# A change to a kernel

A Trainium2 kernel in raw Bass. Each change is traced through the code before it is run; then its result is given, and at the end why.

## The inputs

From the reference program:

~~~python
kernel_name = 'mk_adj_resnorm_d2_adj_r2_251bb5'
~~~

The reference program's inputs, by name, type and shape:

~~~text
x: float32 [64, 128, 256]
adj: float32 [64, 128, 128]
L0_gnn_W: float32 [256, 512]
L1_gnn_W1: float32 [512, 256]
L1_gnn_b1: float32 [512]
L1_gnn_gamma: float32 [512]
L1_gnn_beta: float32 [512]
L1_gnn_W2: float32 [256, 512]
L1_gnn_b2: float32 [256]
~~~

## The kernel

This version passes the check below.

~~~python
import concourse.bass as bass
from concourse import mybir
from contextlib import ExitStack
def gnn_hypergraph_kernel(nc: bass.Bass, x: bass.AP, adj: bass.AP, gnn_w: bass.AP, w1: bass.AP,
                          b1: bass.AP, gamma: bass.AP, beta: bass.AP, w2: bass.AP, b2: bass.AP,
                          out: bass.AP):
    fp32 = mybir.dt.float32
    fp32r = mybir.dt.float32r
    bf16 = mybir.dt.bfloat16
    ALU = mybir.AluOpType
    ACT = mybir.ActivationFunctionType
    AX = mybir.AxisListType
    GRAPHS, P, D = x.shape
    HID = w1.shape[0]
    KD = D // P
    KH = HID // P
    PAIRS = GRAPHS // 2
    EPS_DEG = 1e-6
    EPS_LN = 1e-5
    TINY = 1.17549435e-38
    STAT = D + 2
    x_d = x.rearrange("(n g) p d -> n p g d", g=2)
    adj_d = adj.rearrange("(n g) p e -> n p g e", g=2)
    out_d = out.rearrange("(n g) p d -> n p g d", g=2)
    ctx = ExitStack()
    with ctx:
        def sb(name, shape, dt=fp32):
            return ctx.enter_context(nc.sbuf_tensor(name, shape, dt))
        def sem(name):
            return ctx.enter_context(nc.semaphore(name))
        ident = sb("ident", [P, P])
        ident_bf = sb("ident_bf", [P, P], bf16)
        ones_col = sb("ones_col", [P, 2])
        ones_bf = sb("ones_bf", [P, 2], bf16)
        hid_mean = sb("hid_mean", [P, P])
        minus_half = sb("minus_half", [P, 2])
        floors = sb("floors", [P, 4])
        w0_raw = sb("w0_raw", [P, D // P, 2 * D])
        w1_raw = sb("w1_raw", [P, KH, D])
        w2_raw = sb("w2_raw", [P, D // P, HID])
        wab = [sb(f"wab_{part}", [P, KD, 2 * D], fp32r) for part in ("high", "low")]
        w1t = [sb(f"w1t_{part}", [P, KD, HID], fp32r) for part in ("high", "low")]
        w2t = sb("w2t", [P, KH, D])
        w2g = sb("w2g", [P, KH, D + 2])
        w2c = [sb(f"w2c_{part}", [P, KH, D + 2], fp32r) for part in ("high", "low")]
        b1_col = sb("b1_col", [P, KH])
        gamma_col = sb("gamma_col", [P, KH])
        beta_col = sb("beta_col", [P, KH])
        beta_wide = sb("beta_wide", [P, KH, P])
        b2_rows = sb("b2_rows", [P, D])
        b2_half = sb("b2_half", [P, D])
        beta_w2 = sb("beta_w2", [P, D])
        x_sb = sb("x_sb", [P, 2, 2, D])
        adj_sb = sb("adj_sb", [P, 2, 2, P])
        hub_sb = sb("hub_sb", [P, 2, 2, P])
        sums = sb("sums", [P, 4])
        safe = sb("safe", [P, 4])
        recips = sb("recips", [P, 4])
        dn = sb("dn", [P, 2])
        picked = sb("picked", [P, 2, P])
        edges = sb("edges", [P, 2, P], bf16)
        adj_n = sb("adj_n", [P, 2, P])
        edges_dn = sb("edges_dn", [P, 2, P])
        adj_t = sb("adj_t", [P, 2, 2, P])
        edges_dn_t = sb("edges_dn_t", [P, 2, P])
        counts = sb("counts", [P, 2])
        be = sb("be", [P, 2])
        edges_be_t = sb("edges_be_t", [P, 2, P])
        g_sb = sb("g_sb", [P, 2, 2, P])
        x_t = [sb(f"x_t_{part}", [P, 2, KD, P], fp32r) for part in ("high", "low")]
        yb_sb = sb("yb_sb", [P, 2, D])
        pre1 = sb("pre1", [P, 2, D])
        stats1 = sb("stats1", [P, 2, 6])
        mv1 = sb("mv1", [P, 2, 2])
        veps1 = sb("veps1", [P, 2])
        rstd1 = sb("rstd1", [P, 2])
        x1 = sb("x1", [P, 2, D])
        x1_b2 = sb("x1_b2", [P, 2, 2, D])
        u_t = [sb(f"u_t_{part}", [P, KD, 2, P], fp32r) for part in ("high", "low")]
        h = sb("h", [P, KH, 2, P])
        h_split = [sb(f"h_{part}", [P, KH, 2, P], fp32r) for part in ("high", "low")]
        h_sq = sb("h_sq", [P, KH, 2, P])
        h_sq2 = sb("h_sq2", [P, KH // 2, 2, P])
        h_sq1 = sb("h_sq1", [P, 2, P])
        hsum = sb("hsum", [P, 2, 2])
        mean_sq = sb("mean_sq", [P, 2])
        var_h = sb("var_h", [P, 2])
        veps_h = sb("veps_h", [P, 2])
        rstd_h = sb("rstd_h", [P, 2])
        q_sb = sb("q_sb", [P, 2, D])
        pre2 = sb("pre2", [P, 2, D])
        stats2 = sb("stats2", [P, 2, 6])
        mv2 = sb("mv2", [P, 2, 2])
        veps2 = sb("veps2", [P, 2])
        rstd2 = sb("rstd2", [P, 2])
        shift2 = sb("shift2", [P, 2])
        out_sb = sb("out_sb", [P, 2, 2, D])
        bank = [ctx.enter_context(nc.psum_tensor(f"bank{i}", [P, 512], fp32)) for i in range(8)]
        ps_adj_t = bank[0][:, 0:2 * P]
        ps_edn_t = bank[0][:, 2 * P:4 * P]
        ps_edges_t = bank[1][:, 0:P].bitcast(bf16)
        ps_counts = bank[1][:, P:P + 2]
        ps_g = bank[1][:, 2 * P:4 * P]
        ps_x_t = bank[2]
        ps_y = [bank[3], bank[4]]
        ps_u_t = bank[5]
        ps_f = bank[5]
        ps_z = [bank[6], bank[7]]
        ps_q = [bank[6], bank[7]]
        s_w_in = [sem(f"w{i}_in") for i in range(3)]
        s_vectors_in = sem("vectors_in")
        s_consts = sem("consts")
        s_rows = sem("rows_ready")
        s_w_ps = [sem(f"w{i}_turned") for i in range(3)]
        s_w_hi = [sem(f"w{i}_high_ready") for i in range(3)]
        s_w_lo = [sem(f"w{i}_low_ready") for i in range(3)]
        s_w2t = sem("w2t_ready")
        s_w2g = sem("w2g_ready")
        s_beta_ps = sem("beta_in_psum")
        s_mean_ps = sem("mean_in_psum")
        s_beta_w2 = sem("beta_w2_ready")
        s_centred = sem("w2_centred")
        s_x_in = [sem(f"x_in{i}") for i in range(2)]
        s_adj_in = [sem(f"adj_in{i}") for i in range(2)]
        s_stored = [sem(f"stored{i}") for i in range(2)]
        s_sums = sem("sums_ready")
        s_safe = sem("safe_ready")
        s_recips = sem("recips_ready")
        s_dn = sem("dn_ready")
        s_prep = sem("prep_ready")
        s_adj_ps = sem("adj_transposed")
        s_adj_t = sem("adj_t_ready")
        s_edn_t = sem("edges_dn_t_ready")
        s_counts = sem("counts_ready")
        s_be = sem("be_ready")
        s_ebe_t = sem("edges_be_t_ready")
        s_g_ps = sem("g_in_psum")
        s_g = sem("g_ready")
        s_x_ps = sem("x_transposed")
        s_x_hi = sem("x_t_high_ready")
        s_x_t = sem("x_t_ready")
        s_y_ps = sem("y_in_psum")
        s_yb = sem("yb_ready")
        s_p_ps = sem("p_in_psum")
        s_pre1 = sem("pre1_ready")
        s_stats1 = sem("stats1_ready")
        s_mv1 = sem("mv1_ready")
        s_veps1 = sem("veps1_ready")
        s_rstd1 = sem("rstd1_ready")
        s_x1 = sem("x1_ready")
        s_x1_b2 = sem("x1_b2_ready")
        s_u_ps = sem("u_in_psum")
        s_u_hi = sem("u_t_high_ready")
        s_u_t = sem("u_t_ready")
        s_z_ps = sem("z_in_psum")
        s_h = sem("h_ready")
        s_h_hi = sem("h_high_ready")
        s_h_lo = sem("h_low_ready")
        s_h_sq = sem("h_sq_ready")
        s_h_sq2 = sem("h_sq2_ready")
        s_h_sq1 = sem("h_sq1_ready")
        s_q_ps = sem("q_in_psum")
        s_hsum = sem("hsum_ready")
        s_mean_sq = sem("mean_sq_ready")
        s_var_h = sem("var_h_ready")
        s_veps_h = sem("veps_h_ready")
        s_rstd_h = sem("rstd_h_ready")
        s_q = sem("q_ready")
        s_f_ps = sem("f_in_psum")
        s_pre2 = sem("pre2_ready")
        s_stats2 = sem("stats2_ready")
        s_mv2 = sem("mv2_ready")
        s_veps2 = sem("veps2_ready")
        s_rstd2 = sem("rstd2_ready")
        s_shift2 = sem("shift2_ready")
        s_out = sem("out_ready")
        HIGH, LOW = 0, 1
        PASSES = ((HIGH, HIGH), (HIGH, LOW), (LOW, HIGH))
        H_FIRST = [(HIGH, 0), (HIGH, 1), (LOW, 0), (LOW, 1), (HIGH, 2), (HIGH, 3)]
        H_LAST = [(LOW, 2), (LOW, 3)]
        def nth(i, c, per=1, k=0):
            return 2 * per * i + (per * c + k + 1)
        def loads(i, c):
            return 16 * i + 16 * (c // 2 + 1)
        def run(eng, step, begin=0):
            for t in range(begin, 4):
                step(0, t)
            with eng.Fori(2, PAIRS // 2 - 2) as i:
                step(i, 0)
                step(i, 1)
            for t in range(PAIRS - 4, PAIRS + 3):
                step(0, t)
        def live(i, c):
            return not isinstance(i, int) or 0 <= c < PAIRS
        def later(i, c, least):
            return not isinstance(i, int) or c >= least
        block = ctx.enter_context(nc.Block())
        @block.sync
        def _(sp):
            def load_adj(i, c):
                slot = c % 2
                if later(i, c, 2):
                    sp.wait_ge(s_prep, nth(i, c - 2, 3, 2))
                sp.dma_start(adj_sb[:, slot], adj_d[2 * i + c]).then_inc(s_adj_in[slot], 16)
                for g in range(2):
                    row = adj_d[2 * i + c, 0:1, g, :].to_broadcast([P, P])
                    sp.dma_start(hub_sb[:, slot, g], row).then_inc(s_adj_in[slot], 16)
            def load_x(i, c):
                slot = c % 2
                if later(i, c, 2):
                    sp.wait_ge(s_pre1, nth(i, c - 2, 2, 1))
                sp.dma_start(x_sb[:, slot], x_d[2 * i + c]).then_inc(s_x_in[slot], 16)
            load_x(0, 0)
            sp.dma_start(w0_raw[:, :, :], gnn_w.rearrange("(b p) f -> p b f", p=P)).then_inc(s_w_in[0], 16)
            load_adj(0, 0)
            sp.dma_start(w1_raw[:, :, :], w1.rearrange("(b p) f -> p b f", p=P)).then_inc(s_w_in[1], 16)
            load_x(0, 1)
            load_adj(0, 1)
            with nc.allow_non_contiguous_dma(reason="three vectors of 512, once"):
                for col, vec in ((b1_col, b1), (gamma_col, gamma), (beta_col, beta)):
                    sp.dma_start(col[:, :], vec.rearrange("(k p) -> p k", p=P)).then_inc(s_vectors_in, 16)
            sp.dma_start(b2_rows[:, :], b2.rearrange("(a d) -> a d", a=1).to_broadcast([P, D])).then_inc(s_vectors_in, 16)
            sp.dma_start(w2_raw[:, :, :], w2.rearrange("(b p) f -> p b f", p=P)).then_inc(s_w_in[2], 16)
            load_adj(0, 2)
            def step(i, c):
                if live(i, c + 3):
                    load_adj(i, c + 3)
                if live(i, c - 3):
                    sp.wait_ge(s_out, nth(i, c - 3, 2, 1))
                    sp.dma_start(out_d[2 * i + (c - 3)], out_sb[:, (c - 3) % 2]).then_inc(s_stored[(c - 3) % 2], 16)
                if live(i, c + 2):
                    load_x(i, c + 2)
            run(sp, step)
            for slot in range(2):
                sp.wait_ge(s_stored[slot], 16 * (PAIRS // 2))
        @block.gpsimd
        def _(pool):
            nc.gpsimd.memset(ident[:, :], 0.0).then_inc(s_consts, 1)
            nc.gpsimd.memset(ident_bf[:, :], 0.0).then_inc(s_consts, 1)
            nc.gpsimd.memset(ones_col[:, :], 1.0).then_inc(s_consts, 1)
            nc.gpsimd.memset(ones_bf[:, :], 1.0).then_inc(s_consts, 1)
            nc.gpsimd.memset(hid_mean[:, :], 1.0 / HID).then_inc(s_consts, 1)
            nc.gpsimd.memset(minus_half[:, :], -0.5).then_inc(s_consts, 1)
            nc.gpsimd.memset(floors[:, 0:2], EPS_DEG).then_inc(s_consts, 1)
            nc.gpsimd.memset(floors[:, 2:4], TINY).then_inc(s_consts, 1)
            nc.gpsimd.memset(w2g[:, :, D:D + 2], 1.0).then_inc(s_consts, 1)
            pool.wait_ge(s_consts, 9)
            for m in (ident, ident_bf):
                nc.gpsimd.affine_select(out=m[:, :], in_=m[:, :], compare_op=ALU.not_equal, fill=1.0,
                                        base=0, pattern=[[-1, P]], channel_multiplier=1).then_inc(s_consts, 1)
            pool.wait_ge(s_consts, 11)
            pool.wait_ge(s_rows, 1)
            def inverse_root(i, c, rstd, veps, s_veps, s_rstd):
                pool.wait_ge(s_veps, nth(i, c))
                nc.gpsimd.tensor_tensor(rstd[:, :], veps[:, :], minus_half[:, :], ALU.pow).then_inc(s_rstd, 1)
            def step(i, c):
                if live(i, c - 2):
                    inverse_root(i, c - 2, rstd_h, veps_h, s_veps_h, s_rstd_h)
                if live(i, c - 3):
                    inverse_root(i, c - 3, rstd2, veps2, s_veps2, s_rstd2)
                if live(i, c):
                    inverse_root(i, c, rstd1, veps1, s_veps1, s_rstd1)
                if live(i, c - 1):
                    for b in range(2):
                        pool.wait_ge(s_h_sq, nth(i, c - 1, 2, b))
                        nc.gpsimd.tensor_tensor(h_sq2[:, b], h_sq[:, 2 * b], h_sq[:, 2 * b + 1], ALU.add)\
                            .then_inc(s_h_sq2, 1)
                    pool.wait_ge(s_h_sq2, nth(i, c - 1, 2, 1))
                    nc.gpsimd.tensor_tensor(h_sq1[:, :], h_sq2[:, 0], h_sq2[:, 1], ALU.add).then_inc(s_h_sq1, 1)
                if live(i, c):
                    pool.wait_ge(s_x1, nth(i, c, 2, 1))
                    if later(i, c, 2):
                        pool.wait_ge(s_pre2, nth(i, c - 2, 2, 1))
                    for g in range(2):
                        nc.gpsimd.tensor_tensor(x1_b2[:, c % 2, g], x1[:, g], b2_half[:, :], ALU.add)\
                            .then_inc(s_x1_b2, 1)
            run(pool, step)
        @block.scalar
        def _(act):
            def copy_adj_t(i, c):
                act.wait_ge(s_adj_ps, nth(i, c))
                nc.scalar.activation(adj_t[:, c % 2], ps_adj_t, ACT.Copy).then_inc(s_adj_t, 1)
                nc.scalar.activation(edges_dn_t[:, :], ps_edn_t, ACT.Copy).then_inc(s_edn_t, 1)
            def copy_x_t(i, c):
                act.wait_ge(s_x_ps, nth(i, c))
                nc.scalar.activation(x_t[HIGH][:, :], ps_x_t[:, :], ACT.Copy).then_inc(s_x_hi, 1)
            def high_parts(n, parts, banks):
                for k in range(KD):
                    act.wait_ge(s_w_ps[n], k + 1)
                    nc.scalar.activation(parts[HIGH][:, k], banks[k][:, :], ACT.Copy).then_inc(s_w_hi[n], 1)
            def step(i, c, first=False):
                if live(i, c - 1):
                    act.wait_ge(s_u_ps, nth(i, c - 1))
                    nc.scalar.activation(u_t[HIGH][:, :], ps_u_t[:, :], ACT.Copy).then_inc(s_u_hi, 1)
                if live(i, c):
                    for g in range(2):
                        act.wait_ge(s_y_ps, nth(i, c, 2, g))
                        nc.scalar.activation(yb_sb[:, g], ps_y[g][:, D:2 * D], ACT.Copy).then_inc(s_yb, 1)
                if first:
                    high_parts(1, w1t, ps_z)
                if live(i, c):
                    act.wait_ge(s_g_ps, nth(i, c))
                    nc.scalar.activation(g_sb[:, c % 2], ps_g, ACT.Copy).then_inc(s_g, 1)
                if live(i, c - 3):
                    act.wait_ge(s_shift2, nth(i, c - 3))
                    if later(i, c - 3, 2):
                        act.wait_ge(s_stored[(c - 3) % 2], loads(i, c - 5))
                    for g in range(2):
                        nc.scalar.activation(out_sb[:, (c - 3) % 2, g], pre2[:, g], ACT.Identity,
                                             bias=shift2[:, g:g + 1], scale=rstd2[:, g:g + 1]).then_inc(s_out, 1)
                if live(i, c - 1):
                    for m in range(KH):
                        act.wait_ge(s_z_ps, nth(i, c - 1, KH, m | 1))
                        nc.scalar.activation(h[:, m], ps_z[m // 2][:, (m % 2) * 2 * P:(m % 2 + 1) * 2 * P],
                                             ACT.Relu, bias=b1_col[:, m:m + 1]).then_inc(s_h, 1)
                        if m % 2:
                            act.wait_ge(s_h, nth(i, c - 1, KH, m))
                            nc.scalar.activation(h_split[HIGH][:, m - 1:m + 1], h[:, m - 1:m + 1], ACT.Copy)\
                                .then_inc(s_h_hi, 1)
                    for b in range(2):
                        nc.scalar.activation(h_sq[:, 2 * b:2 * b + 2], h[:, 2 * b:2 * b + 2], ACT.Square)\
                            .then_inc(s_h_sq, 1)
                if live(i, c + 1):
                    copy_x_t(i, c + 1)
                    copy_adj_t(i, c + 1)
            high_parts(0, wab, ps_y)
            copy_x_t(0, 0)
            copy_adj_t(0, 0)
            act.wait_ge(s_vectors_in, 16 * 4)
            step(0, 0, first=True)
            run(act, step, 1)
        @block.vector
        def _(dve):
            def low_part(parts, full, s_high, s_low, value):
                dve.wait_ge(s_high, value)
                nc.vector.tensor_tensor(parts[LOW][:, :], full, parts[HIGH][:, :].bitcast(fp32), ALU.subtract)\
                    .then_inc(s_low, 1)
            def low_parts(n, parts, banks):
                for k in range(KD):
                    dve.wait_ge(s_w_hi[n], k + 1)
                    nc.vector.tensor_tensor(parts[LOW][:, k], banks[k][:, :], parts[HIGH][:, k].bitcast(fp32),
                                            ALU.subtract).then_inc(s_w_lo[n], 1)
            def scale_w2():
                for j in range(2):
                    dve.wait_ge(s_w_ps[2], j + 1)
                    nc.vector.tensor_copy(w2t[:, 2 * j:2 * j + 2], bank[6 + j][:, :]).then_inc(s_w2t, 1)
                dve.wait_ge(s_w2t, 2)
                for k in range(KH):
                    nc.vector.tensor_scalar(w2g[:, k, 0:D], w2t[:, k, :], gamma_col[:, k:k + 1], None, ALU.mult)\
                        .then_inc(s_w2g, 1)
            def centre_w2():
                dve.wait_ge(s_beta_ps, 1)
                nc.vector.tensor_copy(beta_w2[:, :], bank[6][:, 0:D]).then_inc(s_beta_w2, 1)
                dve.wait_ge(s_mean_ps, 1)
                nc.vector.tensor_tensor(w2g[:, :, 0:D], w2g[:, :, 0:D],
                                        bank[7][:, 0:D].unsqueeze(1).to_broadcast([P, KH, D]), ALU.subtract)\
                    .then_inc(s_centred, 1)
                dve.wait_ge(s_centred, 1)
                dve.wait_ge(s_consts, 11)
                nc.vector.tensor_copy(w2c[HIGH][:, :], w2g[:, :]).then_inc(s_w_hi[2], 1)
                low_part(w2c, w2g[:, :], s_w_hi[2], s_w_lo[2], 1)
            def prepare(i, c):
                slot = c % 2
                a = adj_sb[:, slot]
                dve.wait_ge(s_adj_in[slot], 3 * loads(i, c))
                nc.vector.tensor_reduce(sums[:, 0:2], a, AX.X, ALU.add).then_inc(s_sums, 1)
                for g in range(2):
                    nc.vector.scalar_tensor_tensor(
                        out=picked[:, g], in0=adj_sb[:, slot, g], scalar=0.0, in1=hub_sb[:, slot, g],
                        op0=ALU.not_equal, op1=ALU.mult, accum_out=sums[:, 2 + g:3 + g]).then_inc(s_sums, 1)
                if later(i, c, 1):
                    dve.wait_ge(s_adj_ps, nth(i, c - 1))
                nc.vector.tensor_scalar(edges[:, :], a, 0.0, None, ALU.not_equal).then_inc(s_prep, 1)
                dve.wait_ge(s_sums, nth(i, c, 3, 2))
                nc.vector.tensor_tensor(safe[:, :], sums[:, :], floors[:, :], ALU.max).then_inc(s_safe, 1)
                dve.wait_ge(s_safe, nth(i, c))
                nc.vector.reciprocal(recips[:, :], safe[:, :]).then_inc(s_recips, 1)
                dve.wait_ge(s_recips, nth(i, c))
                nc.vector.scalar_tensor_tensor(out=dn[:, :], in0=sums[:, 2:4], scalar=0.0, in1=recips[:, 2:4],
                                               op0=ALU.is_gt, op1=ALU.mult).then_inc(s_dn, 1)
                nc.vector.tensor_tensor(adj_n[:, :], a, recips[:, 0:2].unsqueeze(2).to_broadcast([P, 2, P]),
                                        ALU.mult).then_inc(s_prep, 1)
                dve.wait_ge(s_dn, nth(i, c))
                nc.vector.tensor_tensor(edges_dn[:, :], edges[:, :], dn[:, :].unsqueeze(2).to_broadcast([P, 2, P]),
                                        ALU.mult).then_inc(s_prep, 1)
            def invert_counts(i, c):
                dve.wait_ge(s_adj_ps, nth(i, c))
                nc.vector.tensor_scalar(counts[:, :], ps_counts, 1.0, None, ALU.max).then_inc(s_counts, 1)
                dve.wait_ge(s_counts, nth(i, c))
                nc.vector.reciprocal(be[:, :], counts[:, :]).then_inc(s_be, 1)
            def scale_edges(i, c):
                dve.wait_ge(s_be, nth(i, c))
                nc.vector.tensor_tensor(edges_be_t[:, :], ps_edges_t.rearrange("p (g e) -> p g e", g=2),
                                        be[:, :].unsqueeze(2).to_broadcast([P, 2, P]), ALU.mult)\
                    .then_inc(s_ebe_t, 1)
            def gather(i, c, pre, stats, s_pre, s_stats):
                for g in range(2):
                    dve.wait_ge(s_pre, nth(i, c, 2, g))
                    nc.vector.bn_stats(stats[:, g], pre[:, g]).then_inc(s_stats, 1)
                dve.wait_ge(s_stats, nth(i, c, 2, 1))
            def merge(i, c, stats, mv, veps, s_mv, s_veps):
                for g in range(2):
                    nc.vector.bn_aggr(mv[:, g], stats[:, g]).then_inc(s_mv, 1)
                dve.wait_ge(s_mv, nth(i, c, 2, 1))
                nc.vector.tensor_scalar(veps[:, :], mv[:, :, 1], EPS_LN, None, ALU.add).then_inc(s_veps, 1)
            def low_h(i, c, b):
                dve.wait_ge(s_h_hi, nth(i, c, 2, b))
                part = slice(2 * b, 2 * b + 2)
                nc.vector.tensor_tensor(h_split[LOW][:, part], h[:, part], h_split[HIGH][:, part].bitcast(fp32),
                                        ALU.subtract).then_inc(s_h_lo, 1)
            def step(i, c, first=False):
                if live(i, c - 1):
                    low_part(u_t, ps_u_t[:, :], s_u_hi, s_u_t, nth(i, c - 1))
                if live(i, c - 2):
                    dve.wait_ge(s_rstd_h, nth(i, c - 2))
                    for g in range(2):
                        nc.vector.scalar_tensor_tensor(
                            out=q_sb[:, g], in0=ps_q[g][:, 0:D], scalar=rstd_h[:, g:g + 1], in1=beta_w2[:, :],
                            op0=ALU.mult, op1=ALU.add).then_inc(s_q, 1)
                if live(i, c - 3):
                    merge(i, c - 3, stats2, mv2, veps2, s_mv2, s_veps2)
                if first:
                    low_parts(1, w1t, ps_z)
                if live(i, c + 1):
                    prepare(i, c + 1)
                if live(i, c - 3):
                    dve.wait_ge(s_rstd2, nth(i, c - 3))
                    nc.vector.scalar_tensor_tensor(out=shift2[:, :], in0=mv2[:, :, 0], scalar=-1.0, in1=rstd2[:, :],
                                                   op0=ALU.mult, op1=ALU.mult).then_inc(s_shift2, 1)
                if live(i, c):
                    dve.wait_ge(s_x_in[c % 2], loads(i, c))
                    for g in range(2):
                        dve.wait_ge(s_p_ps, nth(i, c, 2, g))
                        nc.vector.scalar_tensor_tensor(
                            out=pre1[:, g], in0=ps_y[g][:, 0:D], scalar=0.0, in1=x_sb[:, c % 2, g],
                            op0=ALU.max, op1=ALU.add).then_inc(s_pre1, 1)
                    gather(i, c, pre1, stats1, s_pre1, s_stats1)
                if live(i, c - 1):
                    low_h(i, c - 1, 0)
                if live(i, c):
                    merge(i, c, stats1, mv1, veps1, s_mv1, s_veps1)
                if first:
                    scale_w2()
                if live(i, c - 1):
                    low_h(i, c - 1, 1)
                if live(i, c):
                    dve.wait_ge(s_rstd1, nth(i, c))
                    if later(i, c, 1):
                        dve.wait_ge(s_x1_b2, nth(i, c - 1, 2, 1))
                    for g in range(2):
                        nc.vector.tensor_scalar(x1[:, g], pre1[:, g], mv1[:, g, 0:1], rstd1[:, g:g + 1],
                                                ALU.subtract, ALU.mult).then_inc(s_x1, 1)
                if live(i, c - 2):
                    dve.wait_ge(s_x1_b2, nth(i, c - 2, 2, 1))
                    dve.wait_ge(s_f_ps, nth(i, c - 2))
                    if later(i, c - 2, 1):
                        dve.wait_ge(s_out, nth(i, c - 3, 2, 1))
                    for g in range(2):
                        nc.vector.scalar_tensor_tensor(
                            out=pre2[:, g], in0=x1_b2[:, c % 2, g], scalar=2.0, in1=ps_f[:, g * D:(g + 1) * D],
                            op0=ALU.mult, op1=ALU.add).then_inc(s_pre2, 1)
                if live(i, c - 2):
                    gather(i, c - 2, pre2, stats2, s_pre2, s_stats2)
                if live(i, c + 1):
                    low_part(x_t, ps_x_t[:, :], s_x_hi, s_x_t, nth(i, c + 1))
                if live(i, c + 1):
                    invert_counts(i, c + 1)
                if live(i, c - 1):
                    dve.wait_ge(s_q_ps, nth(i, c - 1))
                    for g in range(2):
                        nc.vector.tensor_copy(hsum[:, g], ps_q[g][:, D:D + 3:2]).then_inc(s_hsum, 1)
                    dve.wait_ge(s_hsum, nth(i, c - 1, 2, 1))
                    nc.vector.scalar_tensor_tensor(out=mean_sq[:, :], in0=hsum[:, :, 0], scalar=1.0 / HID ** 2,
                                                   in1=hsum[:, :, 0], op0=ALU.mult, op1=ALU.mult).then_inc(s_mean_sq, 1)
                if live(i, c + 1):
                    scale_edges(i, c + 1)
                if live(i, c - 1):
                    dve.wait_ge(s_mean_sq, nth(i, c - 1))
                    nc.vector.scalar_tensor_tensor(out=var_h[:, :], in0=hsum[:, :, 1], scalar=1.0 / HID,
                                                   in1=mean_sq[:, :], op0=ALU.mult, op1=ALU.subtract).then_inc(s_var_h, 1)
                    dve.wait_ge(s_var_h, nth(i, c - 1))
                    nc.vector.tensor_scalar(veps_h[:, :], var_h[:, :], 0.0, EPS_LN, ALU.max, ALU.add).then_inc(s_veps_h, 1)
                if first:
                    centre_w2()
            dve.wait_ge(s_consts, 11)
            prepare(0, 0)
            low_parts(0, wab, ps_y)
            low_part(x_t, ps_x_t[:, :], s_x_hi, s_x_t, 1)
            invert_counts(0, 0)
            scale_edges(0, 0)
            dve.wait_ge(s_vectors_in, 16 * 4)
            nc.vector.tensor_scalar(b2_half[:, :], b2_rows[:, :], 0.5, None, ALU.mult).then_inc(s_rows, 1)
            nc.vector.tensor_copy(beta_wide[:, :, :], beta_col[:, :].unsqueeze(2).to_broadcast([P, KH, P]))\
                .then_inc(s_rows, 1)
            step(0, 0, first=True)
            run(dve, step, 1)
        @block.tensor
        def _(pe):
            mm = nc.tensor.matmul
            pe.wait_ge(s_consts, 11)
            def turn_weights(n, jobs):
                pe.wait_ge(s_w_in[n], 16)
                for dst, blocks in jobs:
                    for b, src in enumerate(blocks):
                        last = nc.tensor.transpose(dst[:, b * P:(b + 1) * P], src, ident[:, :])
                    last.then_inc(s_w_ps[n], 1)
            def turn_w0():
                turn_weights(0, [(ps_y[k], [w0_raw[:, b, f * D + k * P:f * D + (k + 1) * P]
                                            for f in range(2) for b in range(D // P)]) for k in range(KD)])
            def turn_w1():
                turn_weights(1, [(ps_z[k], [w1_raw[:, b, k * P:(k + 1) * P] for b in range(KH)]) for k in range(KD)])
            def turn_w2():
                pe.wait_ge(s_w_lo[1], KD)
                turn_weights(2, [(ps_z[j], [w2_raw[:, b, k * P:(k + 1) * P] for k in (2 * j, 2 * j + 1)
                                            for b in range(D // P)]) for j in range(2)])
            def reduce_w2():
                pe.wait_ge(s_rows, 2)
                pe.wait_ge(s_w2g, KH)
                for k in range(KH):
                    last = mm(bank[6][:, 0:D], beta_wide[:, k, :], w2t[:, k, :], start=(k == 0), stop=(k == KH - 1))
                last.then_inc(s_beta_ps, 1)
                for k in range(KH):
                    last = mm(bank[7][:, 0:D], hid_mean[:, :], w2g[:, k, 0:D], start=(k == 0), stop=(k == KH - 1))
                last.then_inc(s_mean_ps, 1)
            def turn_x(i, c):
                slot = c % 2
                pe.wait_ge(s_x_in[slot], loads(i, c))
                if later(i, c, 1):
                    pe.wait_ge(s_x_t, nth(i, c - 1))
                for g in range(2):
                    for k in range(KD):
                        last = nc.tensor.transpose(ps_x_t[:, (g * KD + k) * P:(g * KD + k + 1) * P],
                                                   x_sb[:, slot, g, k * P:(k + 1) * P], ident[:, :])
                last.then_inc(s_x_ps, 1)
            def turn_adj(i, c):
                pe.wait_ge(s_prep, nth(i, c, 3, 2))
                if later(i, c, 1):
                    pe.wait_ge(s_adj_t, nth(i, c - 1))
                    pe.wait_ge(s_edn_t, nth(i, c - 1))
                    pe.wait_ge(s_g, nth(i, c - 1))
                for g in range(2):
                    nc.tensor.transpose(ps_adj_t[:, g * P:(g + 1) * P], adj_n[:, g], ident[:, :])
                    nc.tensor.transpose(ps_edn_t[:, g * P:(g + 1) * P], edges_dn[:, g], ident[:, :])
                    nc.tensor.transpose(ps_edges_t[:, g * P:(g + 1) * P], edges[:, g], ident_bf[:, :])
                    last = mm(ps_counts[:, g:g + 1], edges[:, g], ones_bf[:, 0:1], start=True, stop=True)
                last.then_inc(s_adj_ps, 1)
            def product(dst, blocks, left, right):
                for n, (a, b) in enumerate(PASSES):
                    for k in range(blocks):
                        last = mm(dst, left(a, k), right(b, k), start=(n == 0 and k == 0),
                                  stop=(n == len(PASSES) - 1 and k == blocks - 1))
                return last
            def step(i, c, first=False):
                if live(i, c):
                    pe.wait_ge(s_x_t, nth(i, c))
                    for g in range(2):
                        if later(i, c, 1):
                            pe.wait_ge(s_pre1, nth(i, c - 1, 2, g))
                        last = product(ps_y[g][:, :], KD, lambda a, k: x_t[a][:, g, k, :], lambda b, k: wab[b][:, k, :])
                        last.then_inc(s_y_ps, 1)
                if first:
                    turn_w1()
                if live(i, c - 2):
                    pe.wait_ge(s_u_t, nth(i, c - 1) if live(i, c - 1) else nth(i, c - 2))
                    for g in range(2):
                        pe.wait_ge(s_q, nth(i, c - 2, 2, g))
                        last = mm(ps_f[:, g * D:(g + 1) * D], g_sb[:, c % 2, g, :], q_sb[:, g, :],
                                  start=True, stop=True)
                    last.then_inc(s_f_ps, 1)
                if live(i, c):
                    pe.wait_ge(s_ebe_t, nth(i, c))
                    pe.wait_ge(s_edn_t, nth(i, c))
                    for g in range(2):
                        last = mm(ps_g[:, g * P:(g + 1) * P], edges_be_t[:, g, :], edges_dn_t[:, g, :],
                                  start=True, stop=True)
                    last.then_inc(s_g_ps, 1)
                if live(i, c):
                    pe.wait_ge(s_adj_t, nth(i, c))
                    for g in range(2):
                        pe.wait_ge(s_yb, nth(i, c, 2, g))
                        mm(ps_y[g][:, 0:D], adj_t[:, c % 2, g, :], yb_sb[:, g, :], start=False, stop=True,
                           skip_group_check=True)\
                            .then_inc(s_p_ps, 1)
                if live(i, c - 1):
                    pe.wait_ge(s_u_t, nth(i, c - 1))
                    if later(i, c - 1, 1):
                        pe.wait_ge(s_q, nth(i, c - 2, 2, 1))
                    for m in range(KH):
                        last = product(ps_z[m // 2][:, (m % 2) * 2 * P:(m % 2 + 1) * 2 * P], KD,
                                       lambda a, k: w1t[a][:, k, m * P:(m + 1) * P], lambda b, k: u_t[b][:, k])
                        last.then_inc(s_z_ps, 1)
                if live(i, c + 1):
                    turn_x(i, c + 1)
                    turn_adj(i, c + 1)
                if first:
                    turn_w2()
                if live(i, c - 1):
                    for order in (H_FIRST, H_LAST):
                        for g in range(2):
                            for part, m in order:
                                if g == 0 and m % 2 == 0:
                                    pe.wait_ge((s_h_hi, s_h_lo)[part], nth(i, c - 1, 2, m // 2))
                                for other in ((HIGH, LOW) if part == HIGH else (HIGH,)):
                                    mm(ps_q[g][:, 0:D + 2], h_split[part][:, m, g, :], w2c[other][:, m, :],
                                       start=((part, m, other) == (HIGH, 0, HIGH)), stop=((part, m) == H_LAST[-1]))
                if live(i, c):
                    pe.wait_ge(s_g, nth(i, c))
                    if later(i, c, 2):
                        pe.wait_ge(s_pre2, nth(i, c - 2, 2, 1))
                    for g in range(2):
                        pe.wait_ge(s_x1, nth(i, c, 2, g))
                        for k in range(KD):
                            last = mm(ps_u_t[:, (k * 2 + g) * P:(k * 2 + g + 1) * P], x1[:, g, k * P:(k + 1) * P],
                                      g_sb[:, c % 2, g, :], start=True, stop=True)
                    last.then_inc(s_u_ps, 1)
                if live(i, c - 1):
                    pe.wait_ge(s_h_sq1, nth(i, c - 1))
                    for g in range(2):
                        last = mm(ps_q[g][:, STAT:STAT + 1], h_sq1[:, g, :], ones_col[:, 0:1], start=True, stop=True)
                    last.then_inc(s_q_ps, 1)
            turn_w0()
            turn_x(0, 0)
            turn_adj(0, 0)
            pe.wait_ge(s_w_lo[0], KD)
            step(0, 0, first=True)
            reduce_w2()
            pe.wait_ge(s_w_lo[2], 1)
            run(pe, step, 1)
_INS = ['x', 'adj', 'L0_gnn_W', 'L1_gnn_W1', 'L1_gnn_b1', 'L1_gnn_gamma', 'L1_gnn_beta', 'L1_gnn_W2', 'L1_gnn_b2']
_OUTS = [((64, 128, 256), 'float32')]
def kernel(**inputs):
    import numpy as _np
    import concourse.bacc as _bacc
    from concourse import mybir as _mybir
    from concourse.bass_utils import run_bass_kernel_spmd as _run
    nc = _bacc.Bacc("TRN2", target_bir_lowering=False, num_devices=1)
    arrays, args = {}, []
    for name in _INS:
        a = _np.ascontiguousarray(inputs[name])
        arrays[f"in_{name}_dram"] = a
        args.append(nc.dram_tensor(f"in_{name}_dram", a.shape, _mybir.dt.from_np(a.dtype), kind="ExternalInput").ap())
    for i, (shape, dtype) in enumerate(_OUTS):
        dt = _mybir.dt.from_np(_np.dtype(dtype))
        args.append(nc.dram_tensor(f"out_{i}_dram", shape, dt, kind="ExternalOutput").ap())
    gnn_hypergraph_kernel(nc, *args)
    r = _run(nc, [arrays], core_ids=[0])
    got = tuple(r.results[0][f"out_{i}_dram"] for i in range(len(_OUTS)))
    return got[0]
~~~

## The check

Each version is built for the chip and then run in the instruction-level simulator with its race detector on. The run must end, and the outputs must be finite and agree with the reference within bounds. A version can fail by a data race, a semaphore race, a deadlock, NaN or inf, wrong values, a read of memory that it has not written, or a refusal by the build. The simulator fills memory that was never written with NaN and refuses most reads of bytes that still belong to an earlier tile. The race detector takes semaphore waits and drains, with what follows from them, as order. Queue order serves between TensorE's matmuls and transposes, except in the row-tile case below; on another engine it does not order a compute instruction's write after an earlier compute instruction's read, whatever the distance. It also counts as data races, when nothing orders them, two engines on one PSUM bank and 32-partition quadrant, reads included; two matmuls from different row tiles of one tiling mode into one bank and quadrant; and two Pool instructions in which different Q7 cores both read or both write the same 16 partitions, the cores being counted from each operand's start partition. A wait on an engine's compute instruction covers its earlier compute instructions. Most reads of SBUF or PSUM bytes last written under another tensor's name are refused, padding included.

## Change 1, to the kernel above

~~~diff
--- before.py
+++ after.py
@@ -88,12 +88,12 @@
         veps_h = sb("veps_h", [P, 2])
         rstd_h = sb("rstd_h", [P, 2])
         q_sb = sb("q_sb", [P, 2, D])
-        pre2 = sb("pre2", [P, 2, D])
+        pre2 = sb("pre2", [P, 2, 2, D])
         stats2 = sb("stats2", [P, 2, 6])
         mv2 = sb("mv2", [P, 2, 2])
         veps2 = sb("veps2", [P, 2])
-        rstd2 = sb("rstd2", [P, 2])
-        shift2 = sb("shift2", [P, 2])
+        rstd2 = sb("rstd2", [P, 2, 2])
+        shift2 = sb("shift2", [P, 2, 2])
         out_sb = sb("out_sb", [P, 2, 2, D])
         bank = [ctx.enter_context(nc.psum_tensor(f"bank{i}", [P, 512], fp32)) for i in range(8)]
         ps_adj_t = bank[0][:, 0:2 * P]
@@ -104,7 +104,7 @@
         ps_x_t = bank[2]
         ps_y = [bank[3], bank[4]]
         ps_u_t = bank[5]
-        ps_f = bank[5]
+        ps_f = bank[2]
         ps_z = [bank[6], bank[7]]
         ps_q = [bank[6], bank[7]]
         s_w_in = [sem(f"w{i}_in") for i in range(3)]
@@ -252,14 +252,14 @@
             pool.wait_ge(s_rows, 1)
             def inverse_root(i, c, rstd, veps, s_veps, s_rstd):
                 pool.wait_ge(s_veps, nth(i, c))
-                nc.gpsimd.tensor_tensor(rstd[:, :], veps[:, :], minus_half[:, :], ALU.pow).then_inc(s_rstd, 1)
+                nc.gpsimd.tensor_tensor(rstd, veps[:, :], minus_half[:, :], ALU.pow).then_inc(s_rstd, 1)
             def step(i, c):
                 if live(i, c - 2):
-                    inverse_root(i, c - 2, rstd_h, veps_h, s_veps_h, s_rstd_h)
+                    inverse_root(i, c - 2, rstd_h[:, :], veps_h, s_veps_h, s_rstd_h)
                 if live(i, c - 3):
-                    inverse_root(i, c - 3, rstd2, veps2, s_veps2, s_rstd2)
-                if live(i, c):
-                    inverse_root(i, c, rstd1, veps1, s_veps1, s_rstd1)
+                    inverse_root(i, c - 3, rstd2[:, (c - 3) % 2], veps2, s_veps2, s_rstd2)
+                if live(i, c):
+                    inverse_root(i, c, rstd1[:, :], veps1, s_veps1, s_rstd1)
                 if live(i, c - 1):
                     for b in range(2):
                         pool.wait_ge(s_h_sq, nth(i, c - 1, 2, b))
@@ -301,13 +301,6 @@
                 if live(i, c):
                     act.wait_ge(s_g_ps, nth(i, c))
                     nc.scalar.activation(g_sb[:, c % 2], ps_g, ACT.Copy).then_inc(s_g, 1)
-                if live(i, c - 3):
-                    act.wait_ge(s_shift2, nth(i, c - 3))
-                    if later(i, c - 3, 2):
-                        act.wait_ge(s_stored[(c - 3) % 2], loads(i, c - 5))
-                    for g in range(2):
-                        nc.scalar.activation(out_sb[:, (c - 3) % 2, g], pre2[:, g], ACT.Identity,
-                                             bias=shift2[:, g:g + 1], scale=rstd2[:, g:g + 1]).then_inc(s_out, 1)
                 if live(i, c - 1):
                     for m in range(KH):
                         act.wait_ge(s_z_ps, nth(i, c - 1, KH, m | 1))
@@ -323,6 +316,14 @@
                 if live(i, c + 1):
                     copy_x_t(i, c + 1)
                     copy_adj_t(i, c + 1)
+                if live(i, c - 3):
+                    act.wait_ge(s_shift2, nth(i, c - 3))
+                    if later(i, c - 3, 2):
+                        act.wait_ge(s_stored[(c - 3) % 2], loads(i, c - 5))
+                    for g in range(2):
+                        nc.scalar.activation(out_sb[:, (c - 3) % 2, g], pre2[:, (c - 3) % 2, g], ACT.Identity,
+                                             bias=shift2[:, (c - 3) % 2, g:g + 1],
+                                             scale=rstd2[:, (c - 3) % 2, g:g + 1]).then_inc(s_out, 1)
             high_parts(0, wab, ps_y)
             copy_x_t(0, 0)
             copy_adj_t(0, 0)
@@ -343,17 +344,17 @@
             def scale_w2():
                 for j in range(2):
                     dve.wait_ge(s_w_ps[2], j + 1)
-                    nc.vector.tensor_copy(w2t[:, 2 * j:2 * j + 2], bank[6 + j][:, :]).then_inc(s_w2t, 1)
+                    nc.vector.tensor_copy(w2t[:, 2 * j:2 * j + 2], bank[5 + j][:, :]).then_inc(s_w2t, 1)
                 dve.wait_ge(s_w2t, 2)
                 for k in range(KH):
                     nc.vector.tensor_scalar(w2g[:, k, 0:D], w2t[:, k, :], gamma_col[:, k:k + 1], None, ALU.mult)\
                         .then_inc(s_w2g, 1)
             def centre_w2():
                 dve.wait_ge(s_beta_ps, 1)
-                nc.vector.tensor_copy(beta_w2[:, :], bank[6][:, 0:D]).then_inc(s_beta_w2, 1)
+                nc.vector.tensor_copy(beta_w2[:, :], bank[7][:, 0:D]).then_inc(s_beta_w2, 1)
                 dve.wait_ge(s_mean_ps, 1)
                 nc.vector.tensor_tensor(w2g[:, :, 0:D], w2g[:, :, 0:D],
-                                        bank[7][:, 0:D].unsqueeze(1).to_broadcast([P, KH, D]), ALU.subtract)\
+                                        bank[6][:, 0:D].unsqueeze(1).to_broadcast([P, KH, D]), ALU.subtract)\
                     .then_inc(s_centred, 1)
                 dve.wait_ge(s_centred, 1)
                 dve.wait_ge(s_consts, 11)
@@ -425,7 +426,8 @@
                     prepare(i, c + 1)
                 if live(i, c - 3):
                     dve.wait_ge(s_rstd2, nth(i, c - 3))
-                    nc.vector.scalar_tensor_tensor(out=shift2[:, :], in0=mv2[:, :, 0], scalar=-1.0, in1=rstd2[:, :],
+                    nc.vector.scalar_tensor_tensor(out=shift2[:, (c - 3) % 2], in0=mv2[:, :, 0], scalar=-1.0,
+                                                   in1=rstd2[:, (c - 3) % 2],
                                                    op0=ALU.mult, op1=ALU.mult).then_inc(s_shift2, 1)
                 if live(i, c):
                     dve.wait_ge(s_x_in[c % 2], loads(i, c))
@@ -434,6 +436,16 @@
                         nc.vector.scalar_tensor_tensor(
                             out=pre1[:, g], in0=ps_y[g][:, 0:D], scalar=0.0, in1=x_sb[:, c % 2, g],
                             op0=ALU.max, op1=ALU.add).then_inc(s_pre1, 1)
+                if live(i, c - 2):
+                    dve.wait_ge(s_x1_b2, nth(i, c - 2, 2, 1))
+                    dve.wait_ge(s_f_ps, nth(i, c - 2))
+                    if later(i, c - 2, 2):
+                        dve.wait_ge(s_out, nth(i, c - 4, 2, 1))
+                    for g in range(2):
+                        nc.vector.scalar_tensor_tensor(
+                            out=pre2[:, c % 2, g], in0=x1_b2[:, c % 2, g], scalar=2.0, in1=ps_f[:, g * D:(g + 1) * D],
+                            op0=ALU.mult, op1=ALU.add).then_inc(s_pre2, 1)
+                if live(i, c):
                     gather(i, c, pre1, stats1, s_pre1, s_stats1)
                 if live(i, c - 1):
                     low_h(i, c - 1, 0)
@@ -450,19 +462,10 @@
                     for g in range(2):
                         nc.vector.tensor_scalar(x1[:, g], pre1[:, g], mv1[:, g, 0:1], rstd1[:, g:g + 1],
                                                 ALU.subtract, ALU.mult).then_inc(s_x1, 1)
-                if live(i, c - 2):
-                    dve.wait_ge(s_x1_b2, nth(i, c - 2, 2, 1))
-                    dve.wait_ge(s_f_ps, nth(i, c - 2))
-                    if later(i, c - 2, 1):
-                        dve.wait_ge(s_out, nth(i, c - 3, 2, 1))
-                    for g in range(2):
-                        nc.vector.scalar_tensor_tensor(
-                            out=pre2[:, g], in0=x1_b2[:, c % 2, g], scalar=2.0, in1=ps_f[:, g * D:(g + 1) * D],
-                            op0=ALU.mult, op1=ALU.add).then_inc(s_pre2, 1)
-                if live(i, c - 2):
-                    gather(i, c - 2, pre2, stats2, s_pre2, s_stats2)
                 if live(i, c + 1):
                     low_part(x_t, ps_x_t[:, :], s_x_hi, s_x_t, nth(i, c + 1))
+                if live(i, c - 2):
+                    gather(i, c - 2, pre2[:, c % 2], stats2, s_pre2, s_stats2)
                 if live(i, c + 1):
                     invert_counts(i, c + 1)
                 if live(i, c - 1):
@@ -511,22 +514,24 @@
                 turn_weights(1, [(ps_z[k], [w1_raw[:, b, k * P:(k + 1) * P] for b in range(KH)]) for k in range(KD)])
             def turn_w2():
                 pe.wait_ge(s_w_lo[1], KD)
-                turn_weights(2, [(ps_z[j], [w2_raw[:, b, k * P:(k + 1) * P] for k in (2 * j, 2 * j + 1)
+                turn_weights(2, [(bank[5 + j], [w2_raw[:, b, k * P:(k + 1) * P] for k in (2 * j, 2 * j + 1)
                                             for b in range(D // P)]) for j in range(2)])
             def reduce_w2():
                 pe.wait_ge(s_rows, 2)
                 pe.wait_ge(s_w2g, KH)
                 for k in range(KH):
-                    last = mm(bank[6][:, 0:D], beta_wide[:, k, :], w2t[:, k, :], start=(k == 0), stop=(k == KH - 1))
+                    last = mm(bank[7][:, 0:D], beta_wide[:, k, :], w2t[:, k, :], start=(k == 0), stop=(k == KH - 1))
                 last.then_inc(s_beta_ps, 1)
                 for k in range(KH):
-                    last = mm(bank[7][:, 0:D], hid_mean[:, :], w2g[:, k, 0:D], start=(k == 0), stop=(k == KH - 1))
+                    last = mm(bank[6][:, 0:D], hid_mean[:, :], w2g[:, k, 0:D], start=(k == 0), stop=(k == KH - 1))
                 last.then_inc(s_mean_ps, 1)
             def turn_x(i, c):
                 slot = c % 2
                 pe.wait_ge(s_x_in[slot], loads(i, c))
                 if later(i, c, 1):
                     pe.wait_ge(s_x_t, nth(i, c - 1))
+                if later(i, c, 3):
+                    pe.wait_ge(s_pre2, nth(i, c - 3, 2, 1))
                 for g in range(2):
                     for k in range(KD):
                         last = nc.tensor.transpose(ps_x_t[:, (g * KD + k) * P:(g * KD + k + 1) * P],
@@ -561,7 +566,6 @@
                 if first:
                     turn_w1()
                 if live(i, c - 2):
-                    pe.wait_ge(s_u_t, nth(i, c - 1) if live(i, c - 1) else nth(i, c - 2))
                     for g in range(2):
                         pe.wait_ge(s_q, nth(i, c - 2, 2, g))
                         last = mm(ps_f[:, g * D:(g + 1) * D], g_sb[:, c % 2, g, :], q_sb[:, g, :],
@@ -605,8 +609,8 @@
                                        start=((part, m, other) == (HIGH, 0, HIGH)), stop=((part, m) == H_LAST[-1]))
                 if live(i, c):
                     pe.wait_ge(s_g, nth(i, c))
-                    if later(i, c, 2):
-                        pe.wait_ge(s_pre2, nth(i, c - 2, 2, 1))
+                    if first:
+                        pe.wait_ge(s_w2t, 1)
                     for g in range(2):
                         pe.wait_ge(s_x1, nth(i, c, 2, g))
                         for k in range(KD):
~~~

### Trace

1. Hunks in order.
- `pre2`, `rstd2`, `shift2` each gain a slot axis of two.
- `ps_f` moves from bank 5 (shared with `ps_u_t`) to bank 2 (shared with `ps_x_t`).
- Pool: `inverse_root` takes an access pattern; `rstd2` is written at slot `(c - 3) % 2`.
- ACT: the output activation for c-3 moves to the end of the step and uses the slots.
- DVE: `scale_w2` reads banks 5 and 6; `centre_w2` reads beta from 7 and mean from 6.
- DVE: `shift2` is slotted; `pre2` is made right after `pre1`, waiting `s_out` of c-4 (was c-3); `gather` of `pre2` follows `low_part(x_t)`.
- PE: `turn_w2` and `reduce_w2` change banks to match; `turn_x` waits `s_pre2` of c-3; the `s_u_t` wait before f goes; before u, the `s_pre2` wait gives way to `s_w2t >= 1` in the first step.

2. Sizes: P=128, D=256, HID=512, KD=2, KH=4, PAIRS=32. `pre2` grows by 2 KiB per partition and the small tiles by 16 bytes each; the printed tensors total a little over 110 KiB, far below the limit. `rstd2[:, slot]` is [128,2], `pre2[:, slot]` is [128,2,256], and `shift2[:, slot, g:g+1]` is [128,1]. These are legal SBUF operands on Pool, DVE and ACT. Steps run 0, 1..3, then Fori i=2..13 with c=0,1 (pairs 4..27), then 28..34. Since 2i is even, `c % 2` is the right parity inside the loop, and -3 % 2 = 1 agrees too.

3. Bank 2, f after x. Does f(c-2) overwrite transposed x still being read? At step 2, PE first executes `pe.wait_ge(s_x_t, nth(i, c))` for y(2). `s_x_t` comes from DVE's `low_part(x_t, ...)`, which itself waits `s_x_hi`, ACT's copy. Both readers of x(2) are finished before f(0). At steps 32 and 33 there is no y, but the last x, pair 31, was waited for at step 31. Closed.

4. Bank 2, x after f. `turn_x(3)` is issued in step 2 after f(0); `later(i, c, 3)` is true there and it waits `s_pre2` for pair 0, g=1, value 2. That is DVE's read of both halves of `ps_f`. In the loop, `turn_x(i, 1)` waits on c=-2, the pair two before the current step. ACT's copy of x follows `s_x_ps`, so ACT and DVE do not meet on the bank either.

5. Bank 2, f after f, where `turn_x` stops. Step 31 has no `turn_x(32)`, so no `s_pre2` wait in that step makes PE wait for pre2(29). Can f(30) at step 32 hit DVE reading f(29)? f(30) waits `pe.wait_ge(s_q, nth(i, c - 2, 2, g))`, set by DVE's q(30) at step 32. DVE issued pre2(29) in step 31, before it, and a wait on an engine's compute instruction covers its earlier compute instructions. The same holds for f(31) at step 33. Closed. Each f matmul is `start=True, stop=True` on its own columns, so cleared written-bits cost nothing; the Trainium skill says the bits are cleared, not the data.

6. Bank 5 and the removed waits. u(c) overwrites u(c-1), read by ACT and DVE. Before it in the step, z(c-1) waits `s_u_t` for c-1, and that DVE subtract follows `s_u_hi`. f no longer uses bank 5, so u needs no `s_pre2`. The old `s_u_t` wait before f guarded the same bank only. `g_sb[c % 2]` is read by f(c-2) and rewritten by ACT after `s_g_ps` of c, a later PE instruction, so that order remains.

7. Weight setup. `turn_w2` waits `s_w_lo[1] >= 2`: DVE has finished banks 6 and 7, each subtract after ACT's high part. It fills bank 5 (inc 1), then bank 6 (inc 2); `scale_w2` copies `bank[5 + j]` at j+1. u(0) then overwrites bank 5 after `s_w2t >= 1`, the j=0 copy. `reduce_w2` waits `s_w2g >= 4`, after both copies, so bank 6 is free for the mean. Beta in bank 7 has been free since `s_w_lo[1]`. `centre_w2` reads 7 after `s_beta_ps` and 6 after `s_mean_ps`: beta and mean are not swapped. While DVE reads 7, PE writes 6. z(0) begins after `s_w_lo[2] >= 1`, which covers both reads.

8. `pre2` slot reuse. pre2(4) at step 6 uses slot 0, last pair 2. ACT read it in out(2); DVE waits `s_out` for c-4 = 2, value 6. DVE's own `bn_stats` read of pair 2 was followed by its wait on `s_stats`. First trips: pre2(0) and pre2(1) skip the wait and are the first uses; pre2(2) at step 4 waits out(0). Closed.

9. `rstd2` and `shift2` slots. Pool writes rstd2 for pair c-3 at step c; the previous owner is c-5. Pool waits `s_veps2` of c-3, a DVE instruction of step c. DVE's pre2(c-3) in step c-1 waited `s_out` of c-5, after ACT read both small tiles. Example: pair 2 at step 5; pre2(2) at step 4 waited out(0). At the last, pair 31 at step 34; pre2(31) at step 33 waited out(29). DVE's own `shift2` write has the same cover. Closed.

10. Unslotted `mv2`, `stats2`, `veps2`. The old wait on out(c-3) also put shift2(c-4)'s read of `mv2` before merge(c-3). Is that order lost? After shift2(c-4) in step c-1, DVE runs `gather` for pair c-3 and waits its `s_stats`, which covers the earlier read. At step 34 the gather of pair 31 in step 33 serves. `stats2` is rewritten after merge's own `s_mv` wait; `veps2` is rewritten after `s_rstd2` was waited in the previous step.

11. Deadlock. At step c, DVE's pre2(c-2) needs f(c-2), which PE issues before g, p and `turn_x`; f needs q(c-2), earlier on DVE. It needs x1_b2(c-2), from Pool two steps back, and out(c-4), the end of ACT's step c-1. That ACT step needs `s_adj_ps` of c from PE's step c-1 and `s_shift2` of c-4 from DVE's step c-1. `turn_x(c+1)` needs pre2(c-2), which DVE reaches after pre1(c), and p(c) precedes `turn_x`. `low_h(c-1)` needs ACT's h, fed by z(c-1), also before `turn_x`. DVE reaches `low_part(x_t)` only after pre2. SP's step c waits out(c-3), while x(c+1) was requested in step c-1, so no cycle through loads. In step 0, `scale_w2` waits on `turn_w2`, which needs nothing DVE issues later. No cycle appears.

12. ACT's output reads `pre2` and `shift2` after `s_shift2`, and `rstd2` through DVE's wait on `s_rstd2` before `shift2`. `out_sb` still waits `s_stored`. Values are unchanged: the same operands are read in matching slots.

13. No fault is found. The riskiest new access is f(30) and f(31) writing bank 2 with no `turn_x` wait before them; the `s_q` wait closes it through DVE's order of completion. The forecast is a pass.

Verdict before the run: it passes the check (chance of passing: 92 in 100).

### Result

The version passed the check.

## Why change 1 passed

A near version failed with a data race:

~~~text
RaceCondition: Single-core race (core 0)
WRITE(rstd2) without proper synchronization with prior op READ(rstd2) which is Activation instruction #543, but this WRITE is only synchronized with Activation instructions through #542.
Prior Instruction I-764 : ACT Activation wait:S[stored1]>=224 out=[dt.float32@out_sb_set+512:[[1024, 128], [1, 256]]] in=[dt.float32@pre2_set+512:[[1024, 128], [1, 256]], dt.float32@shift2_set:[[2, 128], [1, 1]], dt.float32@rstd2_set:[[2, 128], [1, 1]], 0] func=ActivationFunctionType.Identity  update:S[out_ready]++1
[cut]
~~~

From that version to this one:

~~~diff
--- before.py
+++ after.py
@@ -93,6 +93,6 @@
         mv2 = sb("mv2", [P, 2, 2])
         veps2 = sb("veps2", [P, 2])
-        rstd2 = sb("rstd2", [P, 2])
-        shift2 = sb("shift2", [P, 2])
+        rstd2 = sb("rstd2", [P, 2, 2])
+        shift2 = sb("shift2", [P, 2, 2])
         out_sb = sb("out_sb", [P, 2, 2, D])
         bank = [ctx.enter_context(nc.psum_tensor(f"bank{i}", [P, 512], fp32)) for i in range(8)]
@@ -253,12 +253,12 @@
             def inverse_root(i, c, rstd, veps, s_veps, s_rstd):
                 pool.wait_ge(s_veps, nth(i, c))
-                nc.gpsimd.tensor_tensor(rstd[:, :], veps[:, :], minus_half[:, :], ALU.pow).then_inc(s_rstd, 1)
+                nc.gpsimd.tensor_tensor(rstd, veps[:, :], minus_half[:, :], ALU.pow).then_inc(s_rstd, 1)
             def step(i, c):
                 if live(i, c - 2):
-                    inverse_root(i, c - 2, rstd_h, veps_h, s_veps_h, s_rstd_h)
+                    inverse_root(i, c - 2, rstd_h[:, :], veps_h, s_veps_h, s_rstd_h)
                 if live(i, c - 3):
-                    inverse_root(i, c - 3, rstd2, veps2, s_veps2, s_rstd2)
-                if live(i, c):
-                    inverse_root(i, c, rstd1, veps1, s_veps1, s_rstd1)
+                    inverse_root(i, c - 3, rstd2[:, (c - 3) % 2], veps2, s_veps2, s_rstd2)
+                if live(i, c):
+                    inverse_root(i, c, rstd1[:, :], veps1, s_veps1, s_rstd1)
                 if live(i, c - 1):
                     for b in range(2):
@@ -323,5 +323,6 @@
                     for g in range(2):
                         nc.scalar.activation(out_sb[:, (c - 3) % 2, g], pre2[:, (c - 3) % 2, g], ACT.Identity,
-                                             bias=shift2[:, g:g + 1], scale=rstd2[:, g:g + 1]).then_inc(s_out, 1)
+                                             bias=shift2[:, (c - 3) % 2, g:g + 1],
+                                             scale=rstd2[:, (c - 3) % 2, g:g + 1]).then_inc(s_out, 1)
             high_parts(0, wab, ps_y)
             copy_x_t(0, 0)
@@ -426,5 +427,6 @@
                 if live(i, c - 3):
                     dve.wait_ge(s_rstd2, nth(i, c - 3))
-                    nc.vector.scalar_tensor_tensor(out=shift2[:, :], in0=mv2[:, :, 0], scalar=-1.0, in1=rstd2[:, :],
+                    nc.vector.scalar_tensor_tensor(out=shift2[:, (c - 3) % 2], in0=mv2[:, :, 0], scalar=-1.0,
+                                                   in1=rstd2[:, (c - 3) % 2],
                                                    op0=ALU.mult, op1=ALU.mult).then_inc(s_shift2, 1)
                 if live(i, c):
~~~

The weak point is ACT's output work, moved to the end of its step, where it reads small tiles that Pool and DVE rewrite a step later. Pool's `inverse_root` for pair c-3 now writes `rstd2[:, (c - 3) % 2]`, last owned by pair c-5. It waits `s_veps2`, a DVE instruction that follows pre2(c-3) of the previous step, and pre2(c-3) waited `s_out` of pair c-5. So the old read is over.

The near version had one `rstd2`, last owned by pair c-4. The message's wait `S[stored1]>=224` is `loads(0, 27)`, so the reader is out(29), g=0, in step 32. The write is likely rstd2(30) in step 33: pre2(30) waited only out(28). While u(c-1) is live, DVE's wait on `s_u_hi` covers ACT's out(c-4), so earlier steps were ordered. In step 33 that wait is gone, and the last known ACT instruction, #542, is likely the second `h_sq` of pair 31, which Pool waited for.

In the passing kernel before the change, pre2(c-3) waited out(c-4). The deciding rule, that a wait on an engine's compute instruction covers its earlier compute instructions and not its later ones, comes from the check's text and the message.

On a chip. No chip run of this version is shown, and a pass in the simulator leaves that open.

The trace in hindsight. The forecast was right. Step 9 decided it: with two slots its chain through `s_veps2` and `s_out` of c-5 reaches the last owner, which in the near version was pair c-4, and its last case, pair 31 at step 34, holds.

Step 2 is false twice: "16 bytes each" is the new size of `rstd2` and `shift2`, which grew by 8 bytes each, and "a little over 110 KiB" recounts to about 115 KiB. Neither affects the fit. Step 10 is one pair off in its index: the old wait that put shift2(c-4) before merge(c-3) is the one in step c-1, on out(c-4), since out(c-3) itself needs merge(c-3). The order it then finds through `s_stats` holds.

Step 13 named the f writes into bank 2 as riskiest; the near run broke at `rstd2`. The result settles, for the simulator, the bank 2 sharing, the weight banks and the deadlock doubt.

To carry over. When a read is moved later in a software-pipelined step and a wait is relaxed from one pair back to two, check that every small tile that read uses is slotted as well as the large one. Trace the drain steps by hand, where waits of other stages that ordered the steady state have stopped.
